# A change to a kernel

A Trainium2 kernel in Tile for eight cores. Each change is traced through the code before it is run; then its result is given, and at the end why.

## The inputs

From the reference program:

~~~python
kernel_name = 'mk_hybrid_d1_jaxref_r8_2a3c00'
~~~

The reference program's inputs, by name, type and shape, before any split over the cores:

~~~text
L0_attn_a_x: bfloat16 [8, 512, 128]
L0_attn_a_w_qkv: bfloat16 [384, 128]
L0_attn_a_w_proj: bfloat16 [128, 128]
L0_attn_a_b_proj: bfloat16 [128]
L0_attn_b_W_in: bfloat16 [772, 128]
L0_attn_b_conv_w: bfloat16 [512, 4]
L0_attn_b_conv_b: bfloat16 [512]
L0_attn_b_dt_bias: bfloat16 [4]
L0_attn_b_A_log: bfloat16 [4]
L0_attn_b_D: bfloat16 [4]
L0_attn_b_norm_w: bfloat16 [256]
L0_attn_b_W_out: bfloat16 [128, 256]
L0_ffn_scale: bfloat16 [128]
L0_ffn_gate_w: bfloat16 [16, 128]
L0_ffn_gate_b: bfloat16 [16]
L0_ffn_mlp1_w: bfloat16 [16, 256, 128]
L0_ffn_mlp1_b: bfloat16 [16, 256]
L0_ffn_mlp2_w: bfloat16 [16, 128, 128]
L0_ffn_mlp2_b: bfloat16 [16, 128]
~~~

## The kernel

This version passes the check below. Lines that stand in the diff are not repeated here, as marked.

~~~python
import math
from concourse import bass, mybir
F32 = mybir.dt.float32
BF16 = mybir.dt.bfloat16
F16 = mybir.dt.float16
AF = mybir.ActivationFunctionType
OP = mybir.AluOpType
AX = mybir.AxisListType
ALPHA = 1.702
LIMIT = 7.0
EPS = 1e-5
NE = 16
SILU_CAP = ALPHA * LIMIT / (1.0 + math.exp(-ALPHA * LIMIT))
def input_shard_spec():
    return {"L0_attn_a_x": (("core_a", "core_b", "hbm"), None, None)}
def kernel(tc, ins, outs):
    nc = tc.nc
    pe, dve, act, pool, sp = nc.tensor, nc.vector, nc.scalar, nc.gpsimd, nc.sync
    out = outs[0]
    with (
        tc.tile_pool(name="sb", bufs=1) as sb,
        tc.tile_pool(name="wk", bufs=3) as wk,
        tc.tile_pool(name="ps", bufs=8, space=bass.MemoryType.PSUM) as pp,
    ):
        def S(shape, dt, name):
            return sb.tile(shape, dt, name=name, tag=name)
        def P(shape, dt=F32):
            return pp.tile(shape, dt, name="ps", tag="ps")
        act.preload_act_table_set("natural_log_exp_and_others")
        x = ins["L0_attn_a_x"][0]
        x_nat = S([128, 4, 128], BF16, "x_nat")
        sp.dma_start(out=x_nat[:], in_=x.rearrange("(c s) e -> s c e", s=128))
        wqkv = S([128, 3, 128], BF16, "wqkv")
        act.dma_start(out=wqkv[:], in_=ins["L0_attn_a_w_qkv"].rearrange("(t h) e -> h t e", t=3))
        wproj = S([128, 128], BF16, "wproj")
        act.dma_start(out=wproj[:], in_=ins["L0_attn_a_w_proj"][:, :])
        w2 = S([128, 8, 2, 128], BF16, "w2")
        for a in range(2):
            act.dma_start(out=w2[64 * a : 64 * a + 64, :, :, :],
                         in_=ins["L0_ffn_mlp2_w"][8 * a : 8 * a + 8].rearrange("k (h b) i -> h k b i", b=2))
        x_pj = S([128, 4, 128], BF16, "x_pj")
        sp.dma_start(out=x_pj[:], in_=x.rearrange("(p j) e -> p j e", j=4))
        def bcast_load(name, n, eng):
            t = S([128, n], BF16, "bc_" + name)
            eng.dma_start(out=t[:], in_=ins[name][:].partition_broadcast(128))
            return t
        def row_load(name, n, eng, dt=BF16):
            t = S([1, n], BF16, "row_" + name)
            eng.dma_start(out=t[:], in_=ins[name][:].unsqueeze(0))
            return t
        bproj = bcast_load("L0_attn_a_b_proj", 128, sp)
        gatew = S([NE, 128], BF16, "gatew")
        sp.dma_start(out=gatew[:], in_=ins["L0_ffn_gate_w"][:, :])
        fscale = S([128, 1], BF16, "fscale")
        sp.dma_start(out=fscale[:], in_=ins["L0_ffn_scale"][:].unsqueeze(1))
        gateb = bcast_load("L0_ffn_gate_b", NE, sp)
        w1 = S([128, NE, 128], BF16, "w1")
        sp.dma_start(out=w1[:], in_=ins["L0_ffn_mlp1_w"].rearrange("e (i two) h -> i e two h", two=2)[:, :, 0, :])
        b1r = S([NE, 256], BF16, "b1r")
        sp.dma_start(out=b1r[:], in_=ins["L0_ffn_mlp1_b"][:, :])
        b2 = S([NE, 128], BF16, "b2")
        sp.dma_start(out=b2[:], in_=ins["L0_ffn_mlp2_b"][:, :])
        win = S([128, 6, 128], BF16, "win")
        sp.dma_start(out=win[:], in_=ins["L0_attn_b_W_in"][0:768, :].rearrange("(t c) d -> c t d", c=128))
        windt = S([4, 128], BF16, "windt")
        sp.dma_start(out=windt[:], in_=ins["L0_attn_b_W_in"][768:772, :])
# ... lines 67 to 73 stand in the diff
        alog = bcast_load("L0_attn_b_A_log", 4, sp)
        dvec = bcast_load("L0_attn_b_D", 4, sp)
        normw = S([128, 2], BF16, "normw")
        sp.dma_start(out=normw[:], in_=ins["L0_attn_b_norm_w"].rearrange("(t c) -> c t", c=128))
        wout = S([128, 256], BF16, "wout")
        sp.dma_start(out=wout[:], in_=ins["L0_attn_b_W_out"][:, :])
        ident = S([128, 128], BF16, "ident")
        pool.memset(ident[:], 0.0)
        pool.affine_select(out=ident[:], in_=ident[:], compare_op=OP.not_equal, fill=1.0, base=0,
                           pattern=[[-1, 128]], channel_multiplier=1)
# ... lines 84 to 89 stand in the diff
        zero3 = S([128, 515], F16, "uT")
        uT = zero3
        pool.memset(uT[:, 0:3], 0.0)
        upper = S([128, 128], BF16, "upper")
        pool.memset(upper[:], 1.0)
        pool.affine_select(out=upper[:], in_=upper[:], compare_op=OP.is_ge, fill=0.0, base=0,
                           pattern=[[1, 128]], channel_multiplier=-1)
        slow = S([128, 128], BF16, "slow")
        pool.memset(slow[:], 1.0)
        pool.affine_select(out=slow[:], in_=slow[:], compare_op=OP.is_gt, fill=0.0, base=0,
                           pattern=[[-1, 128]], channel_multiplier=1)
        def stats(xt, name):
            mv = S([128, 4, 2], F32, name + "_mv")
            st = S([128, 4, 6], F32, name + "_st")
            for j in range(4):
                dve.bn_stats(st[:, j, :], xt[:, j, :])
            for j in range(4):
                dve.bn_aggr(mv[:, j, :], st[:, j, :])
            return mv
        junk = S([128, 512], BF16, "junk")
        dve.memset(junk[:], 1.0)
        def warm(n, cols=512):
            w_ps = P([128, 512])
            for _ in range(n):
                pe.matmul(w_ps[:, 0:cols], junk[:, 0:128], junk[:, 0:cols], start=True, stop=True)
        def tr8(src, dt, idt):
            t_ps = P([128, 8, 128], dt)
            for e in range(8):
                pe.transpose(t_ps[:, e, :], src(e), idt[:])
            return t_ps
        def norm_head(emit, xin, nm, eps_i, also, next_set, half_done, filler=None):
            mv = S([128, 4, 2], F32, nm + "_mv")
            st = S([128, 4, 6], F32, nm + "_st")
            r = S([128, 4], F32, nm + "_r")
            t = S([128, 4, 128], F16, nm + "_t")
            tT_ps = [P([128, 2, 128], F16) for _ in range(2)]
            for j in range(4):
                emit(j)
                if j > 0:
                    dve.bn_stats(st[:, j - 1, :], xin[:, j - 1, :])
            dve.bn_stats(st[:, 3, :], xin[:, 3, :])
            for j in range(4):
                dve.bn_aggr(mv[:, j, :], st[:, j, :])
            ln = S([128, 4], F32, nm + "_ln")
            act.activation(ln[:], mv[:, :, 1], AF.Ln, bias=eps[:, eps_i : eps_i + 1])
            if also is not None:
                ln2 = S([128, 4], F32, nm + "_ln2")
                act.activation(ln2[:], mv[:, :, 1], AF.Ln, bias=eps[:, 1:2])
            act.activation(r[:], ln[:], AF.Exp, scale=-0.5)
            if also is not None:
                act.activation(also[:], ln2[:], AF.Exp, scale=-0.5)
# ... lines 141 to 151 stand in the diff
            act.activation(l[:], v, AF.Ln, bias=bias, scale=scale)
            act.activation(out_t[:], l[:], AF.Exp, scale=-0.5)
        SETA = "natural_log_exp_and_others"
        SETS = "silu_and_others"
        order = tc.manual_schedule(engines={mybir.EngineType.PE, mybir.EngineType.Activation, mybir.EngineType.DVE})
        order.__enter__()
        warm(6)
        m_ps = P([128, 128])
        pe.matmul(m_ps[:], wqkv[:, 0, :], wqkv[:, 1, :], start=True, stop=True)
        wvp_ps = P([128, 2, 128], BF16)
        pe.transpose(wvp_ps[:, 0, :], wqkv[:, 2, :], ident[:])
        pe.transpose(wvp_ps[:, 1, :], wproj[:], ident[:])
        warm(3)
        m_sb = S([128, 128], F16, "m_sb")
        act.mul(m_sb[:], m_ps[:], 1.0 / math.sqrt(8.0))
        mv = stats(x_nat, "a")
        dve.tensor_copy(identh[:], ident[:])
        rstd = S([128, 4], F32, "a_r")
        lnexp(rstd, mv[:, :, 1], eps[:, 1:2], 1.0, "a")
        h = S([128, 4, 128], F16, "h")
        hT_ps = P([128, 512], F16)
        for j in range(4):
            dve.tensor_scalar(h[:, j, :], x_nat[:, j, :], mv[:, j, 0:1], rstd[:, j : j + 1], OP.subtract, OP.mult)
            pe.transpose(hT_ps[:, j * 128 : (j + 1) * 128], h[:, j, :], identh[:])
        wvp = S([128, 2, 128], BF16, "wvp")
        act.copy(wvp[:], wvp_ps[:])
        hT = S([128, 512], F16, "hT")
        dve.tensor_copy(hT[:], hT_ps[:])
        w2T = S([128, NE, 128], BF16, "w2T")
        def w2tr(half):
            return tr8(lambda n: w2[:, 4 * half + n // 2, n % 2, :], BF16, ident)
        def w2ev(half, ps):
            o = w2T[:].rearrange("i (a k) (b h) -> i a (k b) h", a=2, b=2)[:, :, 8 * half : 8 * half + 8, :]
            act.copy(o.rearrange("i a m h -> i m a h"), ps[:].rearrange("i m (a h) -> i m a h", a=2))
        aT = S([128, 512], F16, "aT")
        for i in range(2):
            a_ps = P([128, 256])
            pe.matmul(a_ps[:], m_sb[:], hT[:, 256 * i : 256 * i + 256], start=True, stop=True)
            if i == 0:
                act.copy(aT[:, 0:256], a_ps[:])
            else:
                dve.tensor_copy(aT[:, 256:512], a_ps[:])
        w2a = w2tr(0)
        w2ev(0, w2a)
        x_rb = S([128, 4, 128], F32, "x_rb")
        pool.tensor_tensor(x_rb[:], x_pj[:], bproj[:].unsqueeze(1).to_broadcast([128, 4, 128]), OP.add)
        nmx = S([128, 4], F32, "nmx")
        ssum = S([128, 4], F32, "ssum")
        rsum = S([128, 4], F32, "rsum")
        p_sb = S([128, 4, 512], F16, "p_sb")
        wpn = S([128, 4, 128], F16, "wpn")
        s_ps = []
        for j in range(4):
            sp_ = P([128, 512])
            pe.matmul(sp_[:], aT[:, j * 128 : (j + 1) * 128], hT[:], start=True, stop=True)
            s_ps.append(sp_)
            if j == 1:
                v_ps = P([128, 4, 128])
                for j in range(4):
# ... lines 211 to 224 stand in the diff
            z_ps = P([128, 4, 128])
            for kb in range(4):
                pe.matmul(z_ps[:, kb, :], p_sb[:, j, kb * 128 : (kb + 1) * 128], wpn[:, j, :], start=(kb == 0), stop=(kb == 3),
                          skip_group_check=True)
            return z_ps
        def ymm(j):
            for kb in range(4):
                pe.matmul(y_ps[j // 2][:, j % 2, :], v[:, kb, :], z_sb[:, j, kb, :], start=(j % 2 == 0 and kb == 0),
                          stop=(j % 2 == 1 and kb == 3), skip_group_check=True)
        dve.reciprocal(rsum[:, 0:2], ssum[:, 0:2])
        dve.tensor_scalar_mul(wpn[:, 0, :], wvp[:, 1, :], rsum[:, 0:1])
        dve.tensor_scalar_mul(wpn[:, 1, :], wvp[:, 1, :], rsum[:, 1:2])
        for j in (2, 3):
            dve.reciprocal(rsum[:, j : j + 1], ssum[:, j : j + 1])
            dve.tensor_scalar_mul(wpn[:, j, :], wvp[:, 1, :], rsum[:, j : j + 1])
        zp = [zmm(j) for j in range(4)]
        act.copy(z_sb[:, 0, :, :], zp[0][:])
# ... lines 242 to 251 stand in the diff
        pool.tensor_scalar(b1e[:], b1r[:].rearrange("e (i two) -> e i two", two=2)[:, :, 0], 1.0, 1.0, OP.mult, OP.mult)
        b2s = S([NE, 128], F16, "b2s")
        pool.tensor_scalar(b2s[:].rearrange("e (b h) -> e h b", b=2), b2[:].rearrange("e (h b) -> e h b", b=2), ALPHA / 8.0, 1.0, OP.mult, OP.mult)
        gb_ps = P([128, 2, NE], BF16)
        pe.transpose(gb_ps[:, 0, :], gatew[:], ident[0:NE, 0:NE])
        pe.transpose(gb_ps[:, 1, :], b1e[:], ident[0:NE, 0:NE])
        gwT = S([128, NE], BF16, "gwT")
        b1T = S([128, NE], F32, "b1T")
        act.copy(gwT[:], gb_ps[:, 0, :])
# ... lines 261 to 267 stand in the diff
        wdt = S([128, 4], BF16, "wdt")
        nega = S([128, 4], F32, "nega")
        warm(4)
        x1 = S([128, 4, 128], F32, "x1")
        def emit_x1(j):
            dve.tensor_tensor(x1[:, j, :], y_ps[j // 2][:, j % 2, :], x_rb[:, j, :], OP.add)
        wz = winT[:, 0:2, :].rearrange("d a c -> d (a c)")
# ... lines 275 to 280 stand in the diff
        cbc = S([128, 4], F32, "cbc")
        def late_weights():
            dve.tensor_copy(w1T[:, 8:16, :], w1b[:])
            act.activation(nega[:], alog[:], AF.Exp)
            act.copy(wdt[:], wdt_ps[:])
# ... lines 286 to 291 stand in the diff
            pool.tensor_copy(cbc[:], convbc[:])
# ... lines 293 to 299 stand in the diff
            NSPLIT = 4
            def hid_half(e, a):
                h_ps = P([128, 256])
                pe.matmul(h_ps[:], w1T[:, e, :], tT[:, 2 * a : 2 * a + 2, :], start=True, stop=True)
                act.activation(s[:, e, 256 * a : 256 * a + 256], h_ps[:], AF.Silu, bias=b1T[:, e : e + 1], scale=ALPHA)
            def logits(a):
                for j in (2 * a, 2 * a + 1):
                    pe.matmul(lg[:, j, :], tT[:, j, :], gwT[:], start=(j == 0), stop=(j == 3), skip_group_check=True)
            def half_done(a, tT_ps):
                if a == 0:
                    dve.tensor_scalar_mul(tT[:, 0:2, :], tT_ps[:], fsc[:, 0:1])
                    for e in range(NSPLIT):
                        hid_half(e, 0)
                    logits(0)
                else:
                    dve.tensor_scalar_mul(tT[:, 2:4, :], tT_ps[:], fsc[:, 0:1])
                    logits(1)
                    for e in range(2):
                        hid_half(e, 1)
            r1 = S([128, 4], F32, nm + "r1")
            mv = norm_head(emit, xin, nm, 0, r1, SETS, half_done, filler)
            b1p = S([128, 4], F32, nm + "b1p")
            nmb = S([128, 4], F32, nm + "nmb")
            base = S([128, 4, 128], F32, nm + "base")
            pool.tensor_scalar(b1p[:], r1[:], 1.0, 1.0, OP.mult, OP.add)
            pool.tensor_tensor(nmb[:], mv[:, :, 0], r1[:], OP.mult)
            for j in range(4):
                pool.tensor_scalar(base[:, j, :], xin[:, j, :], b1p[:, j : j + 1], nmb[:, j : j + 1], OP.mult, OP.subtract)
            after_base()
            def hid(e):
                h_ps = P([128, 512])
                pe.matmul(h_ps[:], w1T[:, e, :], tT[:].rearrange("p j e -> p (j e)"), start=True, stop=True)
                act.activation(s[:, e, :], h_ps[:], AF.Silu, bias=b1T[:, e : e + 1], scale=ALPHA)
            def clamp(e, n):
                dve.tensor_scalar_min(s[:, e : e + n, :], s[:, e : e + n, :], SILU_CAP)
            lgs = S([128, 4, NE], F32, nm + "lgs")
            dve.tensor_tensor(lgs[:], lg[:], gateb[:].unsqueeze(1).to_broadcast([128, 4, NE]), OP.add)
            v8 = S([128, 4, 8], F32, nm + "v8")
            for j in range(4):
                dve.max(v8[:, j, :], lgs[:, j, :])
            z = S([128, 4, NE], F32, nm + "z")
            dve.tensor_tensor(z[:], lgs[:], v8[:, :, 0:1].to_broadcast([128, 4, NE]), OP.subtract)
            th = S([128, 4, NE], F32, nm + "th")
            act.activation(th[:], z[:], AF.Tanh, scale=0.5)
            mask = S([128, 4, NE], F32, nm + "mask")
# ... lines 345 to 352 stand in the diff
            dve.scalar_tensor_tensor(num[:], th[:], 1.0, mask[:], OP.add, OP.mult)
            dve.reciprocal(den[:], den[:])
            em = S([128, 4, NE], F16, nm + "em")
            dve.tensor_tensor(em[:], num[:], den[:], OP.mult)
# ... lines 357 to 363 stand in the diff
                    for j in range(4):
                        pe.transpose(r_ps[:, i, j * 128 : (j + 1) * 128], em[:, j, e + i : e + i + 1].to_broadcast([128, 128]),
                                     identh[:])
                return r_ps[:]
            sws = S([128, NE, 512], F16, "sws")
            def mul(e, n, rows):
                dve.tensor_tensor(sws[:, e : e + n, :], s[:, e : e + n, :], rows, OP.mult)
            def down(e, half):
                for k in range(2):
                    j = 2 * half + k
                    pe.matmul(acc[half][:, k, :], sws[:, e, j * 128 : (j + 1) * 128], w2T[:, e, :], start=False,
                              stop=(e == NE - 1 and k == 1), skip_group_check=True)
            def down2(e):
                for i in range(2):
                    down(e + i, 0)
                    down(e + i, 1)
            rT_ps = P([NE, 512], F16)
            for j in range(4):
                pe.transpose(rT_ps[:, j * 128 : (j + 1) * 128], em[:, j, :], identh[:])
            rT = S([NE, 512], F16, nm + "rT")
            rb = S([128, NE - FROM, 512], F16, "rb")
# ... lines 385 to 424 stand in the diff
                down2(e - 2)
            clamp(14, 2)
            mul(12, 2, rows(12, 2))
            down2(10)
            mul(14, 1, rows(14, 1))
            down2(12)
            mul(15, 1, rows(15, 1))
            down(14, 0)
            down(14, 1)
            down(15, 0)
            down(15, 1)
            def emit_out(j):
                dve.scalar_tensor_tensor(
                    xout[:, j, :].rearrange("p (h b) -> p b h", b=2), acc[j // 2][:, j % 2, :].rearrange("p (b h) -> p b h", b=2),
# ... lines 439 to 445 stand in the diff
            if a == 0:
                dve.tensor_copy(uTj[:, 0:2, :], u_ps[:])
            else:
                dve.tensor_copy(uTj[:, 2:4, :], u_ps[:])
        norm_head(emit_x2, x2, "m", 1, None, "softplus", u_done)
        warm(2)
        dt_ps = P([128, 4, 4])
        pe.matmul(dt_ps[:], ones[0:1, :], dtb[:].unsqueeze(1).to_broadcast([1, 4, 4]), start=True, stop=False, skip_group_check=True)
        for c in range(4):
            pe.matmul(dt_ps[:, c, :], uT[:, 3 + 128 * c : 131 + 128 * c], wdt[:], start=False, stop=(c == 3),
# ... lines 456 to 462 stand in the diff
            for w in ws:
                pe.matmul(b_ps[:], wc[:, w, t * 128 : (t + 1) * 128], uT[:, w : w + 512], start=(w == 0), stop=(w == 3))
        PAIRS = [(0, 1), (0, 2), (0, 3), (1, 2), (1, 3), (2, 3)]
        efac = S([128, 9, 4], F32, "efac")
        def decays():
            cum_ps = P([128, 9, 4])
            def mm(lo, hi, l, c, start, stop):
                pe.matmul(cum_ps[:, lo:hi, :], l[:], dtab[:, 4 * c : 4 * c + 4].unsqueeze(1).to_broadcast([128, hi - lo, 4]),
                          start=start, stop=stop, skip_group_check=True)
            for c in range(1, 4):
                mm(c - 1, c, upper, c, c == 1, False)
            mm(3, 6, slow, 0, False, False)
            mm(6, 8, slow, 1, False, False)
            mm(8, 9, slow, 2, False, False)
# ... lines 477 to 546 stand in the diff
        gT = S([128, 2, 512], BF16, "gT")
        g2T = S([128, 2, 512], BF16, "g2T")
        def xh(c):
            return xb[:, c, :].rearrange("s (h p) -> s h p", h=4)
        def wide(v):
# ... lines 552 to 619 stand in the diff
        for j in range(4):
# ... lines 621 to 627 stand in the diff
        def nothing():
            pass
        xo = S([128, 4, 128], BF16, "xo")
        emit_xo = ffn(emit_x3, x3, "f2", xo, nothing, SETS)
        for j in range(4):
            emit_xo(j)
        order.__exit__(None, None, None)
        every = S([128, 2, 8, 256], BF16, "every")
        xof = xo[:].rearrange("p (a j) e -> p a (j e)", a=2)
        outv = out.rearrange("r (p a j) e -> p a r (j e)", a=2, j=2)
        with tc.collective(replica_groups=[list(range(8))], shared_outs=[every[:]], sems=2) as cc:
            incs = [cc.remote_dma_broadcast_einops(every[:, i], xof[:, i, :], remote_sem=cc.sems[i], repeat="R p f -> S p R f")
                    for i in range(2)]
            for i in range(2):
                cc.wait_inc(cc.sems[i], incs[i], acquire=[every[:, i]])
        for i in range(2):
            sp.dma_start(out=outv[:, i], in_=every[:, i])
~~~

## The check

Each version is built for the chip and then run in the instruction-level simulator with its race detector on. The run must end, and the outputs must be finite and agree with the reference within bounds. A version can fail by a data race, a semaphore race, a deadlock, NaN or inf, wrong values, a read of memory that it has not written, or a refusal by the build. The simulator fills memory that was never written with NaN and refuses most reads of bytes that still belong to an earlier tile. Tile gives a tile its slot at its first write; tiles of one tag take their slots in the order in which the code first writes them, while other ready work may be reordered; a deadlock over slots is found when the kernel is built.

## Change 1, to the kernel above

~~~diff
--- before.py
+++ after.py
@@ -67,7 +67,7 @@
         convw = S([128, 512, 4], BF16, "convw")
         sp.dma_start(out=convw[:].rearrange("p c w -> p (c w)"),
                      in_=ins["L0_attn_b_conv_w"].rearrange("c w -> (c w)").partition_broadcast(128))
-        convbr = row_load("L0_attn_b_conv_b", 512, sp)
+        convbr = bcast_load("L0_attn_b_conv_b", 512, sp)
         convbc = S([128, 4], BF16, "convbc")
         sp.dma_start(out=convbc[:], in_=ins["L0_attn_b_conv_b"].rearrange("(t c) -> c t", c=128))
         dtb = row_load("L0_attn_b_dt_bias", 4, sp)
@@ -84,6 +84,8 @@
         identh = S([128, 128], F16, "identh")
         ones = S([128, 128], BF16, "ones")
         dve.memset(ones[:], 1.0)
+        onesh = S([128, 128], F16, "onesh")
+        pool.memset(onesh[:], 1.0)
         eps = S([128, 2], F32, "eps")
         dve.memset(eps[:, 0:1], EPS * EPS / (1.0 + EPS))
         dve.memset(eps[:, 1:2], EPS)
@@ -141,11 +143,12 @@
             if filler is not None:
                 filler()
             act.preload_act_table_set(next_set)
-            for a in range(2):
-                for j in (2 * a, 2 * a + 1):
-                    dve.tensor_scalar(t[:, j, :], xin[:, j, :], mv[:, j, 0:1], r[:, j : j + 1], OP.subtract, OP.mult)
-                    pe.transpose(tT_ps[a][:, j % 2, :], t[:, j, :], identh[:])
-                half_done(a, tT_ps[a])
+            for j in range(4):
+                dve.tensor_scalar(t[:, j, :], xin[:, j, :], mv[:, j, 0:1], r[:, j : j + 1], OP.subtract, OP.mult)
+                pe.transpose(tT_ps[j // 2][:, j % 2, :], t[:, j, :], identh[:])
+                if j == 2:
+                    half_done(0, tT_ps[0])
+            half_done(1, tT_ps[1])
             return mv
         def lnexp(out_t, v, bias, scale, name):
             l = S(list(out_t.shape), F32, name + "_l")
@@ -211,14 +214,13 @@
                     pe.matmul(v_ps[:, j, :], hT[:, j * 128 : (j + 1) * 128], wvp[:, 0, :], start=(j == 0), stop=(j == 3),
                               skip_group_check=True)
         w1T = S([128, NE, 128], BF16, "w1T")
+        warm(3)
         w1a = tr8(lambda e: w1[:, e, :], BF16, ident)
-        warm(8)
+        warm(2)
+        v = S([128, 4, 128], BF16, "v")
         for j in range(4):
             dve.reduce_max(nmx[:, j : j + 1], s_ps[j][:], axis=AX.X, negate=True)
             act.activation(p_sb[:, j, :], s_ps[j][:], AF.Exp, bias=nmx[:, j : j + 1], accum_out=ssum[:, j : j + 1])
-        dve.tensor_copy(w1T[:, 0:8, :], w1a[:])
-        v = S([128, 4, 128], BF16, "v")
-        dve.tensor_copy(v[:], v_ps[:])
         z_sb = S([128, 4, 4, 128], BF16, "z_sb")
         y_ps = [P([128, 2, 128]) for _ in range(2)]
         def zmm(j):
@@ -242,10 +244,12 @@
         act.copy(z_sb[:, 1, :, :], zp[1][:])
         dve.tensor_copy(z_sb[:, 2, :, :], zp[2][:])
         dve.tensor_copy(z_sb[:, 3, :, :], zp[3][:])
+        act.copy(v[:], v_ps[:])
+        for j in range(4):
+            ymm(j)
+        act.copy(w1T[:, 0:8, :], w1a[:])
         w2b = w2tr(1)
         w2ev(1, w2b)
-        for j in range(4):
-            ymm(j)
         fsc = S([128, 1], F32, "fsc")
         pool.tensor_scalar(fsc[:], fscale[:], (1.0 + EPS) ** -0.5, 1.0, OP.mult, OP.mult)
         b1e = S([NE, 128], BF16, "b1e")
@@ -261,7 +265,6 @@
         act.mul(b1T[:], gb_ps[:, 1, :], ALPHA)
         wint_ps = tr8(lambda i: win[:, i, :] if i < 6 else wout[:, 128 * (i - 6) : 128 * (i - 5)], BF16, ident)
         winT = S([128, 8, 128], BF16, "winT")
-        act.copy(winT[:], wint_ps[:])
         w1b = tr8(lambda e: w1[:, 8 + e, :], BF16, ident)
         wdt_ps = P([128, 4], BF16)
         pe.transpose(wdt_ps[:], windt[:], ident[0:4, 0:4])
@@ -275,6 +278,7 @@
         wxbc = winT[:, 2:6, :].rearrange("d a c -> d (a c)")
         wc = S([128, 4, 512], F16, "wc")
         woT = S([128, 2, 128], BF16, "woT")
+        convb128 = S([128, 256], F16, "convb128")
         nw = S([128, 2], F32, "nw")
         di = S([128, 4, 128], BF16, "di")
         dv = S([128, 4], F32, "dv")
@@ -286,6 +290,7 @@
         def pool_weights():
             for w in range(4):
                 pool.tensor_tensor(wc[:, w, :], wxbc, convw[:, :, w], OP.mult)
+            pool.tensor_scalar(convb128[:], convbr[:, 0:256], 1.0 / 128.0, 1.0, OP.mult, OP.mult)
             pool.tensor_copy(nw[:], normw[:])
             for t in range(2):
                 pool.tensor_scalar(woT[:, t, :], winT[:, 6 + t, :], nw[:, t : t + 1], 1.0, OP.mult, OP.mult)
@@ -293,7 +298,7 @@
             pool.tensor_copy(dv[:], dvec[:])
             for hh in range(4):
                 pool.tensor_scalar(di[:, hh, :], ident[:], dv[:, hh : hh + 1], 1.0, OP.mult, OP.mult)
-        def ffn(emit, xin, nm, xout, after_base, last_set, filler=None):
+        def ffn(emit, xin, nm, xout, after_base, last_set, filler=None, mid=None):
             tT = S([128, 4, 128], F16, nm + "tT")
             s = S([128, NE, 512], F16, nm + "s")
             lg = P([128, 4, NE])
@@ -345,8 +350,10 @@
             dve.tensor_tensor(mask[:], lgs[:], v8[:, :, 3:4].to_broadcast([128, 4, NE]), OP.is_ge)
             for e in range(2, NSPLIT):
                 hid_half(e, 1)
-            for e in range(NSPLIT, 6):
+            for e in range(NSPLIT, 8):
                 hid(e)
+            if mid is not None:
+                mid()
             den = S([128, 4, NE], F32, nm + "den")
             dve.tensor_scalar(den[:], th[:], -1.0, 1.0, OP.mult, OP.add)
             num = S([128, 4, NE], F32, nm + "num")
@@ -357,7 +364,7 @@
             sm = S([128, 4], F32, nm + "sm")
             rs = S([128, 4], F32, nm + "rs")
             acc = [P([128, 2, 128]) for _ in range(2)]
-            FROM = 6
+            FROM = 8
             def route(e):
                 r_ps = P([128, 2, 512], F16)
                 for i in range(2):
@@ -385,40 +392,39 @@
             def rows(e, n):
                 return rb[:, e - FROM : e - FROM + n, :]
             r0 = route(0)
-            hid(6)
-            hid(7)
             r2 = route(2)
             clamp(0, 2)
             dve.tensor_copy(rT[:], rT_ps[:])
             for e in range(FROM, NE):
                 sp.dma_start(out=rb[:, e - FROM, :], in_=rT[e : e + 1, :].unsqueeze(1).to_broadcast([1, 128, 512]))
+            hid(8)
             for j in range(4):
                 pe.matmul(acc[j // 2][:, j % 2, :], rT[:, j * 128 : (j + 1) * 128], b2s[:], start=(j % 2 == 0), stop=False,
                           skip_group_check=True)
             clamp(2, 2)
             mul(0, 2, r0)
             dve.reduce_sum(sm[:], em[:], axis=AX.X)
-            hid(8)
             hid(9)
             r4 = route(4)
             clamp(4, 2)
             mul(2, 2, r2)
             dve.tensor_scalar_mul(sm[:], sm[:], ALPHA / 8.0)
-            down2(0)
             hid(10)
             hid(11)
+            down2(0)
+            r6 = route(6)
             clamp(6, 2)
             mul(4, 2, r4)
             dve.reciprocal(rs[:], sm[:])
-            down2(2)
             hid(12)
             hid(13)
+            down2(2)
             clamp(8, 2)
-            mul(6, 2, rows(6, 2))
-            down2(4)
+            mul(6, 2, r6)
             hid(14)
             hid(15)
             act.preload_act_table_set(last_set)
+            down2(4)
             for e in (8, 10):
                 clamp(e + 2, 2)
                 mul(e, 2, rows(e, 2))
@@ -439,7 +445,7 @@
                     rs[:, j : j + 1], base[:, j, :].rearrange("p (h b) -> p b h", b=2), OP.mult, OP.add)
             return emit_out
         x2 = S([128, 4, 128], F32, "x2")
-        emit_x2 = ffn(emit_x1, x1, "f1", x2, pool_weights, SETA, late_weights)
+        emit_x2 = ffn(emit_x1, x1, "f1", x2, pool_weights, SETA, late_weights, lambda: act.copy(winT[:], wint_ps[:]))
         warm(13)
         uTj = uT[:, 3:515].rearrange("d (p j) -> d j p", j=4)
         def u_done(a, u_ps):
@@ -456,7 +462,7 @@
                       skip_group_check=True)
         dt = S([128, 4, 4], F32, "dt")
         act.activation(dt[:], dt_ps[:], AF.Softplus)
-        act.preload_act_table_set(SETS)
+        act.preload_act_table_set(SETA)
         dtab = S([128, 16], BF16, "dtab")
         dve.tensor_tensor(dtab[:].rearrange("s (c h) -> s c h", c=4), dt[:], nega[:].unsqueeze(1).to_broadcast([128, 4, 4]), OP.mult)
         def taps(b_ps, t, ws):
@@ -477,70 +483,65 @@
             mm(4, 6, ones, 1, False, False)
             mm(5, 6, ones, 2, False, False)
             mm(7, 8, ones, 2, False, True)
-            cth = S([128, 9, 4], F32, "cth")
-            act.activation(cth[:], cum_ps[:], AF.Tanh, scale=0.5)
-            cden = S([128, 9, 4], F32, "cden")
-            dve.tensor_scalar(cden[:], cth[:], 1.0, 1.0, OP.mult, OP.add)
-            cnum = S([128, 9, 4], F32, "cnum")
-            dve.tensor_scalar(cnum[:], cth[:], -1.0, 1.0, OP.mult, OP.add)
-            dve.reciprocal(cden[:], cden[:])
-            dve.tensor_tensor(efac[:], cnum[:], cden[:], OP.mult)
+            act.activation(efac[:], cum_ps[:], AF.Exp, scale=-1.0)
+        ud = S([128, 16, 128], BF16, "ud")
+        def make_ud(c, eng):
+            eng.tensor_tensor(
+                ud[:, 4 * c : 4 * c + 4, :], upper[:].unsqueeze(1).to_broadcast([128, 4, 128]),
+                dtab[:, 4 * c : 4 * c + 4].unsqueeze(2).to_broadcast([128, 4, 128]), OP.mult)
+        ell = S([128, 4, 4, 128], BF16, "ell")
+        def seg(c):
+            sg = P([128, 4, 128])
+            pe.matmul(sg[:], slow[:], ud[:, 4 * c : 4 * c + 4, :], start=True, stop=True)
+            act.activation(ell[:, c, :, :], sg[:], AF.Exp, scale=-1.0)
+        def xproj(c):
+            x_ps = P([128, 2, 256])
+            for k in range(2):
+                pe.matmul(x_ps[:, k, :], onesh[:], convb128[:], start=(k == 0), stop=False, skip_group_check=True)
+                for w in range(4):
+                    t0 = 128 * (c + k) + w
+                    pe.matmul(x_ps[:, k, :], uT[:, t0 : t0 + 128], wc[:, w, 0:256], start=False, stop=(k == 1 and w == 3),
+                              skip_group_check=True)
+            return x_ps
+        def zproj(c):
+            z_ps = P([128, 2, 256])
+            for k in range(2):
+                pe.matmul(z_ps[:, k, :], uT[:, 3 + 128 * (c + k) : 131 + 128 * (c + k)], wz, start=(k == 0),
+                          stop=(k == 1), skip_group_check=True)
+            return z_ps
+        make_ud(3, pool)
+        for c in range(3):
+            make_ud(c, dve)
         b_ps = P([128, 512])
         c_ps = P([128, 512])
         taps(b_ps, 2, range(3))
         decays()
         taps(b_ps, 2, range(3, 4))
-        bT = S([128, 512], BF16, "bT")
-        cT = S([128, 512], BF16, "cT")
-        act.activation(bT[:], b_ps[:], AF.Silu, bias=cbc[:, 2:3])
-        taps(c_ps, 3, range(4))
-        act.activation(cT[:], c_ps[:], AF.Silu, bias=cbc[:, 3:4])
-        ud = S([128, 16, 128], BF16, "ud")
-        for c in range(4):
-            dve.tensor_tensor(
-                ud[:, 4 * c : 4 * c + 4, :], upper[:].unsqueeze(1).to_broadcast([128, 4, 128]),
-                dtab[:, 4 * c : 4 * c + 4].unsqueeze(2).to_broadcast([128, 4, 128]), OP.mult)
+        taps(c_ps, 3, range(1))
+        seg(0)
+        taps(c_ps, 3, range(1, 3))
+        seg(1)
+        taps(c_ps, 3, range(3, 4))
+        x0_ps = xproj(0)
+        seg(3)
+        seg(2)
+        act.preload_act_table_set(SETS)
+        x2_ps = xproj(2)
         wfac = S([128, 6, 4], F32, "wfac")
         pool.tensor_tensor(wfac[:, 0:3, :], efac[:, 3:6, :], dt[:, 0:1, :].to_broadcast([128, 3, 4]), OP.mult)
         pool.tensor_tensor(wfac[:, 3:5, :], efac[:, 6:8, :], dt[:, 1:2, :].to_broadcast([128, 2, 4]), OP.mult)
         pool.tensor_tensor(wfac[:, 5, :], efac[:, 8, :], dt[:, 2, :], OP.mult)
         xb = S([128, 4, 256], BF16, "xb")
         sz = S([128, 4, 256], BF16, "sz")
-        def xproj(c):
-            x_ps = P([128, 2, 256])
-            pe.matmul(x_ps[:], ones[0:1, :], convbr[:, 0:256].unsqueeze(1).to_broadcast([1, 2, 256]), start=True, stop=False,
-                      skip_group_check=True)
-            for k in range(2):
-                for w in range(4):
-                    t0 = 128 * (c + k) + w
-                    pe.matmul(x_ps[:, k, :], uT[:, t0 : t0 + 128], wc[:, w, 0:256], start=False, stop=(k == 1 and w == 3),
-                              skip_group_check=True)
-            act.activation(xb[:, c : c + 2, :], x_ps[:], AF.Silu)
-        def zproj(c):
-            z_ps = P([128, 2, 256])
-            for k in range(2):
-                pe.matmul(z_ps[:, k, :], uT[:, 3 + 128 * (c + k) : 131 + 128 * (c + k)], wz, start=(k == 0),
-                          stop=(k == 1), skip_group_check=True)
-            act.activation(sz[:, c : c + 2, :], z_ps[:], AF.Silu)
-        gm = S([128, 4, 128], BF16, "gm")
-        goff = S([128, 6, 128], BF16, "goff")
-        xproj(0)
-        xproj(2)
-        gt_ps = P([128, 4, 128])
-        for c in range(4):
-            pe.matmul(gt_ps[:, c, :], bT[:, 128 * c : 128 * c + 128], cT[:, 128 * c : 128 * c + 128], start=(c == 0),
-                      stop=(c == 3), skip_group_check=True)
-        dve.tensor_tensor(gm[:], gt_ps[:], upper[:].unsqueeze(1).to_broadcast([128, 4, 128]), OP.mult)
-        go_ps = P([128, 3, 128])
-        pe.matmul(go_ps[:], bT[:, 0:128], cT[:, 128:512], start=True, stop=True)
-        go2_ps = P([128, 3, 128])
-        pe.matmul(go2_ps[:, 0:2, :], bT[:, 128:256], cT[:, 256:512], start=True, stop=False, skip_group_check=True)
-        pe.matmul(go2_ps[:, 2, :], bT[:, 256:384], cT[:, 384:512], start=False, stop=True, skip_group_check=True)
-        zproj(0)
-        zproj(2)
-        act.preload_act_table_set(SETA)
-        dve.tensor_copy(goff[:, 0:3, :], go_ps[:])
-        dve.tensor_copy(goff[:, 3:6, :], go2_ps[:])
+        bT = S([128, 512], BF16, "bT")
+        cT = S([128, 512], BF16, "cT")
+        act.activation(xb[:, 0:2, :], x0_ps[:], AF.Silu)
+        act.activation(xb[:, 2:4, :], x2_ps[:], AF.Silu)
+        act.activation(bT[:], b_ps[:], AF.Silu, bias=cbc[:, 2:3])
+        act.activation(cT[:], c_ps[:], AF.Silu, bias=cbc[:, 3:4])
+        z0_ps = zproj(0)
+        act.activation(sz[:, 0:2, :], z0_ps[:], AF.Silu)
+        z2_ps = zproj(2)
         wm = S([128, 4, 4, 128], BF16, "wm")
         dtx = S([128, 4, 4, 64], BF16, "dtx")
         xst = S([128, 6, 4, 64], BF16, "xst")
@@ -552,68 +553,93 @@
             return v.unsqueeze(2).to_broadcast([128, 4, 64])
         for i in (0, 1, 3, 2, 4, 5):
             pool.tensor_tensor(xst[:, i, :, :], xh(PAIRS[i][0]), wide(wfac[:, i, :]), OP.mult)
-        ell = S([128, 4, 4, 128], BF16, "ell")
-        def seg(c):
-            sg = P([128, 4, 128])
-            pe.matmul(sg[:], slow[:], ud[:, 4 * c : 4 * c + 4, :], start=True, stop=True)
-            act.activation(ell[:, c, :, :], sg[:], AF.Exp, scale=-1.0)
         for c in range(4):
-            seg(c)
             dve.tensor_tensor(dtx[:, c, :, :], xh(c), wide(dt[:, c, :]), OP.mult)
+        y_ps = [P([128, 2, 4, 64]) for _ in range(2)]
         yi_sb = S([128, 4, 4, 64], BF16, "yi_sb")
-        def inter_mm(c, yi_ps):
-            ids = [i for i, p in enumerate(PAIRS) if p[1] == c]
-            for n, i in enumerate(ids):
-                pe.matmul(yi_ps, goff[:, i, :], xst[:, i, :, :], start=(n == 0), stop=(n == len(ids) - 1), skip_group_check=True)
-            dve.tensor_tensor(yi_sb[:, c, :, :], yi_ps, wide(efac[:, c - 1, :]), OP.mult)
-        y_ps = [P([128, 2, 4, 64]) for _ in range(2)]
-        def inter_add(c, start):
-            pe.matmul(y_ps[c // 2][:, c % 2, :, :], ident[:], yi_sb[:, c, :, :], start=start, stop=False, skip_group_check=True)
         def skip(c, start):
             for hh in range(4):
                 pe.matmul(y_ps[c // 2][:, c % 2, hh, :], di[:, hh, :], xb[:, c, hh * 64 : hh * 64 + 64],
                           start=(start and hh == 0), stop=False, skip_group_check=True)
+        for c in range(4):
+            skip(c, c % 2 == 0)
+        warm(2)
+        gm = S([128, 4, 128], BF16, "gm")
+        goff = S([128, 6, 128], BF16, "goff")
+        gt_ps = P([128, 4, 128])
+        for c in range(4):
+            pe.matmul(gt_ps[:, c, :], bT[:, 128 * c : 128 * c + 128], cT[:, 128 * c : 128 * c + 128], start=(c == 0),
+                      stop=(c == 3), skip_group_check=True)
+        dve.tensor_tensor(gm[:], gt_ps[:], upper[:].unsqueeze(1).to_broadcast([128, 4, 128]), OP.mult)
+        go_ps = P([128, 3, 128])
+        pe.matmul(go_ps[:], bT[:, 0:128], cT[:, 128:512], start=True, stop=True)
+        go2_ps = P([128, 3, 128])
+        pe.matmul(go2_ps[:, 0:2, :], bT[:, 128:256], cT[:, 256:512], start=True, stop=False, skip_group_check=True)
+        pe.matmul(go2_ps[:, 2, :], bT[:, 256:384], cT[:, 384:512], start=False, stop=True, skip_group_check=True)
+        act.copy(goff[:, 0:3, :], go_ps[:])
+        act.copy(goff[:, 3:6, :], go2_ps[:])
+        act.activation(sz[:, 2:4, :], z2_ps[:], AF.Silu)
+        act.preload_act_table_set(SETA)
+        def inter_mm(c):
+            yi_ps = P([128, 4, 64])
+            ids = [i for i, p in enumerate(PAIRS) if p[1] == c]
+            for n, i in enumerate(ids):
+                pe.matmul(yi_ps[:], goff[:, i, :], xst[:, i, :, :], start=(n == 0), stop=(n == len(ids) - 1), skip_group_check=True)
+            return yi_ps
+        def inter_sb(c, yi_ps):
+            dve.tensor_tensor(yi_sb[:, c, :, :], yi_ps[:], wide(efac[:, c - 1, :]), OP.mult)
+        def inter_add(c):
+            pe.matmul(y_ps[c // 2][:, c % 2, :, :], ident[:], yi_sb[:, c, :, :], start=False, stop=False, skip_group_check=True)
         def local(c):
-            dve.tensor_tensor(wm[:, c, :, :], ell[:, c, :, :], gm[:, c, :].unsqueeze(1).to_broadcast([128, 4, 128]), OP.mult)
             for hh in range(4):
                 pe.matmul(y_ps[c // 2][:, c % 2, hh, :], wm[:, c, hh, :], dtx[:, c, hh, :], start=False,
                           stop=(c % 2 == 1 and hh == 3), skip_group_check=True)
+        def mix(c):
+            dve.tensor_tensor(wm[:, c, :, :], ell[:, c, :, :], gm[:, c, :].unsqueeze(1).to_broadcast([128, 4, 128]), OP.mult)
         g = S([128, 4, 256], BF16, "g")
-        def gate(c, n):
-            dve.tensor_tensor(g[:, c : c + n, :], y_ps[c // 2][:, c % 2 : c % 2 + n, :, :].rearrange("s c h p -> s c (h p)"),
-                              sz[:, c : c + n, :], OP.mult)
+        def gate(c):
+            dve.tensor_tensor(g[:, c : c + 2, :], y_ps[c // 2][:].rearrange("s c h p -> s c (h p)"), sz[:, c : c + 2, :], OP.mult)
         def flip(i):
-            gt2 = P([128, 2, 256], BF16)
-            for k in range(2):
-                for t in range(2):
-                    pe.transpose(gt2[:, t, 128 * k : 128 * k + 128], g[:, 2 * i + k, 128 * t : 128 * t + 128], ident[:])
-            act.activation(g2T[:, :, 256 * i : 256 * i + 256], gt2[:], AF.Square)
-            dve.tensor_copy(gT[:, :, 256 * i : 256 * i + 256], gt2[:])
-        for c in range(4):
-            skip(c, c % 2 == 0)
-        yi_ps = P([128, 2, 4, 64])
-        inter_mm(1, yi_ps[:, 0, :, :])
-        inter_mm(2, yi_ps[:, 1, :, :])
+            ps = [P([128, 256], BF16) for _ in range(2)]
+            for t in range(2):
+                for k in range(2):
+                    pe.transpose(ps[t][:, 128 * k : 128 * k + 128], g[:, 2 * i + k, 128 * t : 128 * t + 128], ident[:])
+            return ps
+        def unflip(i, ps):
+            cols = slice(256 * i, 256 * i + 256)
+            dve.tensor_copy(gT[:, 0, cols], ps[0][:])
+            act.activation(g2T[:, 1, cols], ps[1][:], AF.Square)
+            act.activation(g2T[:, 0, cols], ps[0][:], AF.Square)
+            dve.tensor_copy(gT[:, 1, cols], ps[1][:])
+        mix(0)
+        mix(1)
         local(0)
-        inter_add(1, False)
+        yi1 = inter_mm(1)
+        inter_sb(1, yi1)
+        yi2 = inter_mm(2)
         local(1)
-        yi3_ps = P([128, 4, 64])
-        inter_mm(3, yi3_ps[:])
-        inter_add(2, False)
+        mix(2)
+        inter_add(1)
+        inter_sb(2, yi2)
+        gate(0)
         local(2)
-        gate(0, 2)
-        inter_add(3, False)
+        yi3 = inter_mm(3)
+        inter_add(2)
+        f0 = flip(0)
+        inter_sb(3, yi3)
+        mix(3)
+        inter_add(3)
         local(3)
-        flip(0)
-        gate(2, 1)
-        gate(3, 1)
-        flip(1)
+        gate(2)
+        unflip(0, f0)
+        f1 = flip(1)
+        unflip(1, f1)
         warm(2)
         ss_ps = P([128, 4])
-        for j in range(4):
-            for t in range(2):
-                pe.matmul(ss_ps[:, j : j + 1], g2T[:, t, j : 512 : 4], ones[:, 0:1], start=(j == 0 and t == 0),
-                          stop=(j == 3 and t == 1), skip_group_check=True)
+        for t in (1, 0):
+            for j in range(4):
+                pe.matmul(ss_ps[:, j : j + 1], g2T[:, t, j : 512 : 4], ones[:, 0:1], start=(j == 0 and t == 1),
+                          stop=(j == 3 and t == 0), skip_group_check=True)
         rr = S([128, 4], F32, "g_r")
         lnexp(rr, ss_ps[:], eps[:, 1:2], 1.0 / 256.0, "g")
         o_ps = [P([128, 2, 128]) for _ in range(2)]
@@ -621,7 +647,7 @@
             for t in range(2):
                 pe.matmul(o_ps[j // 2][:, j % 2, :], gT[:, t, j : 512 : 4], woT[:, t, :], start=(j % 2 == 0 and t == 0),
                           stop=(j % 2 == 1 and t == 1), skip_group_check=True)
-        warm(6)
+        warm(8)
         x3 = S([128, 4, 128], F32, "x3")
         def emit_x3(j):
             dve.scalar_tensor_tensor(x3[:, j, :], o_ps[j // 2][:, j % 2, :], rr[:, j : j + 1], x2[:, j, :], OP.mult, OP.add)
~~~

### Trace

1. The hunks, in order.
 - `convbr` becomes a [128, 512] broadcast load. `onesh` F16 is added on Pool.
 - `norm_head` is reordered around `half_done`.
 - Attention: warm counts change. The `v` and `w1T[:, 0:8]` copies move to ScalarE, and `ymm` comes ahead of `w2tr(1)`.
 - `act.copy(winT[:], wint_ps[:])` is removed from its early place.
 - `convb128` F16 is added, written in `pool_weights`.
 - `ffn` gains `mid`, the hid range goes to 8, `FROM` becomes 8 and `route(6)` is added. The first `ffn` call passes a lambda that copies `winT`.
 - The middle mixer: tanh-based decay becomes Exp, and `seg`, `xproj`, `zproj`, `skip`, `flip` and `gate` are reordered. `ss_ps` is summed in order t = 1, 0. The last warm becomes 8.

2. Bias operand. The old path multiplied `ones[0:1, :]` by `convbr`, a contraction over one partition. The new one multiplies `onesh` [128, 128] by `convb128`, which holds bias/128 on all 128 partitions. 128 × b/128 = b, so the sum is the same. `pool.tensor_scalar(convb128[:], convbr[:, 0:256], 1.0 / 128.0, ...)` has SBUF operands only, legal for Pool. The `onesh` memset precedes every use. Closed.

3. `norm_head`. Does `half_done(0)` read `tT_ps[0]` complete? Trips j = 0 and j = 1 write `tT_ps[0][:, 0]` and `[:, 1]`. Trip j = 2 writes `tT_ps[1][:, 0]`, then `half_done(0, tT_ps[0])` runs. Trip j = 3 writes `tT_ps[1][:, 1]`, and `half_done(1, ...)` follows the loop. Both halves are whole when read. `logits(0)` with start at j = 0 still precedes `logits(1)`.

4. Attention slots, tag "ps", 8 slots. Order of first writes: s0, s1, v_ps, s2, s3 make five, then a warm tile, w1a, and a warm tile. The four Exp reads free s0..s3. `zmm` takes four, with v_ps and w1a still held: six. `ymm` adds two y_ps: eight at most. ScalarE order is z0, z1, `act.copy(v[:], v_ps[:])`, then the w1T copy. `ymm` needs v, which needs only v_ps and earlier ScalarE work, so there is no cycle. `w2b` then finds slots freed by the z copies. Closed.

5. Setup PSUM. After this, y_ps (two), wint_ps, w1b and wdt_ps are held: five. w1b and wdt_ps are released by `late_weights`, the filler in `norm_head`, and y_ps by `emit_x1`. wint_ps now lives until `mid`. The first FFN then has wint_ps, tT0, tT1, four h_ps and lg: eight, with the h tiles freed by Silu in ScalarE order. ScalarE reaches `mid` after hid(4..7) with nothing after it needed. No slot cycle appears.

6. The moved `winT` copy: who writes `winT` before each reader? The hunk deletes `act.copy(winT[:], wint_ps[:])`, which stood right after `winT = S([128, 8, 128], BF16, "winT")`. The only write left is the lambda in `emit_x2 = ffn(emit_x1, x1, "f1", x2, pool_weights, SETA, late_weights, lambda: act.copy(winT[:], wint_ps[:]))`. By the signature `ffn(emit, xin, nm, xout, after_base, last_set, filler=None, mid=None)`, `after_base` is `pool_weights` and `mid` is the lambda.

7. Inside `ffn`, run in code order:
 - `mv = norm_head(...)`, which calls `filler()` = `late_weights`.
 - `b1p`, `nmb`, and four `base` writes on Pool.
 - `after_base()`, so `pool_weights` is issued here.
 - `lgs`, `v8`, `z`, `th`, `mask`, hid_half for e = 2, 3, hid(4..7).
 - `if mid is not None: mid()`, so the `winT` copy is issued here.
 
 `pool_weights` therefore precedes the copy by more than a dozen statements.

8. What does `pool_weights` read? Its first loop, w = 0..3, is `pool.tensor_tensor(wc[:, w, :], wxbc, convw[:, :, w], OP.mult)`, with `wxbc = winT[:, 2:6, :].rearrange("d a c -> d (a c)")`. Later, `pool.tensor_scalar(woT[:, t, :], winT[:, 6 + t, :], nw[:, t : t + 1], ...)` reads blocks 6 and 7. Could a dependency hold these reads until the copy? Tile builds its dependencies from accesses in code order: a read already recorded cannot wait for a write recorded later. The later write would instead have to follow the read as write-after-read. PE, Activation and DVE are under `manual_schedule`; Pool is not, but reordering respects recorded dependencies, and the one recorded here points the wrong way. Tag "winT" is unique with `bufs=1`, and no other printed line writes it. At the first such read the tile has no bytes written and no slot given by a first write. The suspicion stands: all four `wc` taps and both `woT` blocks read `winT` before its only write.

9. `ffn` body. `FROM = 8` gives `rb` shape [128, 8, 512], and the DMA loop covers e = 8..15, indices 0..7. `rows(8, 2)` reads indices 0 and 1. e = 6 and 7 are fed by `r6 = route(6)`. hid(8)..hid(15) are issued once each, and hid(0..7) come earlier. `mul(4, 2, r4)` precedes `down2(4)`. The indices agree.

10. Mixer. The old factor (1 − tanh(x/2)) / (1 + tanh(x/2)) equals exp(−x), so `act.activation(efac[:], cum_ps[:], AF.Exp, scale=-1.0)` matches. SETA is preloaded before it and SETS before the Silu calls. `make_ud(3, pool)` has SBUF operands. Slots: b, c, x0 and x2 are held while sg and cum are freed by Exp; z0 and z2 make six, and y_ps comes after Silu frees others. `skip` starts each y bank at even c, and `local(1)` and `local(3)` stop them. `flip(0)` reads g from `gate(0)`, issued after `local(1)` and `inter_add(1)`. No further fault shows.

11. Weighing. The reordered slots and the arithmetic close. The `winT` read before its write follows from code order alone, on every schedule, and comes in the first FFN. NaN spreading through `wc` would only be a consequence, since the read itself is the first violation. The forecast is a failure by reading memory never written.

Verdict before the run: it reads memory that it has not written, or goes out of bounds (chance of passing: 3 in 100).

### Result

The version read memory that it had not written, or went out of bounds.

~~~text
concourse.bass_interp.WorkerFailure: Worker process crashed during simulation: 1 (exit code 1), 2 (exit code 1), 3 (exit code 1), 4 (exit code 1), 5 (exit code 1), 6 (exit code 1), 7 (exit code 1), 8 (exit code 1)
Worker 1 raised RuntimeError: Attempt to read data for sbuf tensor winT_369 (id: 61) accessed memory that's uninitialized
(The other workers' errors are in this exception's `raised`, and on stderr.)
~~~

## Trying a fix

Steps 6 to 8 already found this fault. The message's uninitialised sbuf tensor `winT_369` (id 61), read in worker 1, is `winT`, read by `pool_weights` ahead of the copy in `mid`. All eight workers crashed. The repair must issue that copy before `pool_weights`.

~~~diff
--- before.py
+++ after.py
@@ -446,5 +446,8 @@
             return emit_out
         x2 = S([128, 4, 128], F32, "x2")
-        emit_x2 = ffn(emit_x1, x1, "f1", x2, pool_weights, SETA, late_weights, lambda: act.copy(winT[:], wint_ps[:]))
+        def mid_weights():
+            act.copy(winT[:], wint_ps[:])
+            pool_weights()
+        emit_x2 = ffn(emit_x1, x1, "f1", x2, lambda: None, SETA, late_weights, mid_weights)
         warm(13)
         uTj = uT[:, 3:515].rearrange("d (p j) -> d j p", j=4)
~~~

The copy now stands before every reader of `winT` in code order, so Tile makes the Pool reads wait for it. It keeps its late place on ScalarE, and no PSUM tile is added. `wc`, `woT`, `convb128` and the other Pool results are first needed after this `ffn` call. The remaining risk is a fault in the rewritten mixer that the early crash hid, such as a wrong value or a race; steps 9 and 10 found none. Chance of passing: 88 in 100.

The patched version passed the check.

The pass confirms that the copy must be issued before `pool_weights`. The patch cures the fault: Tile now makes the Pool reads wait for the write. It keeps the late `winT` copy, so the Pool reads of `winT` now come after the ScalarE work of `hid(7)`. Putting the copy into `late_weights` would also order it first, without its late place; no run tested that. The patched version was not run on a chip.

## Why change 1 failed

The rule that decides the case is that Tile takes a read-after-write dependency in code order: a read that is issued first cannot wait for a write that is issued later. It comes from Tile's tracking of accesses. Before the change, the early `act.copy(winT[:], wint_ps[:])` protected the same `pool_weights` lines.

A chip would be harmed: `wc` and `woT` would be formed from whatever bytes lay in SBUF, and nothing in the printed lines recomputes them. That is not run.

The trace in hindsight. The forecast of the trace was right, by the real cause: steps 6 to 8 decided it, with step 7 giving the call order.

Steps 4, 5 and 10 count slots by hand. The patched version adds no PSUM tile and leaves the order of the copies on ScalarE as the change had it. It was built and run without a deadlock, which agrees with the conclusion of those steps that no slot cycle appears, though it does not confirm each count.

To carry over. When a copy that fills a tile is moved into a callback, compare the place where the callback is called with every place where the tile or a view of it is read, in another callback or outside one, since Tile orders reads and writes as the code issues them.
